# A change to a kernel

A Trainium2 kernel in raw Bass. Each change is traced through the code before it is run; then its result is given, and at the end why.

## The inputs

The reference program's inputs, by name, type and shape:

~~~text
x: float32 [6250, 128]
src: int32 [200000]
dst: int32 [200000]
edge_attr_3: float32 [200000, 3]
edge_type_50: int32 [200000]
edge_weight: float32 [200000]
L0_gnn_bases: float32 [4, 128, 128]
L0_gnn_comps: float32 [50, 4]
L0_gnn_alpha: float32 [50, 1]
L1_gnn_W_up0: float32 [32, 32]
L1_gnn_W_up1: float32 [32, 32]
L1_gnn_mlp_w0: float32 [8, 64]
L1_gnn_mlp_b0: float32 [64]
L1_gnn_mlp_w1: float32 [64, 64]
L1_gnn_mlp_b1: float32 [64]
L1_gnn_mlp_w2: float32 [64, 128]
L1_gnn_mlp_b2: float32 [128]
L1_gnn_W_out0: float32 [64, 32]
L1_gnn_W_out1: float32 [64, 32]
~~~

## The kernel

This version passes the check below. Parts that the changes do not touch are left out, as marked.

~~~python
import numpy as np
import concourse.bass as bass
import concourse.mybir as mybir
from contextlib import ExitStack
F32, BF16, I32 = mybir.dt.float32, mybir.dt.bfloat16, mybir.dt.int32
ALU = mybir.AluOpType
ACT = mybir.ActivationFunctionType
AXX = mybir.AxisListType.X
P = 128
D = 128
NODES = 6250
NT = -(-NODES // P) + 1
NPAD = NT * P
EDGES = 200000
TPS = 4
RING = 8
GROUPS = 16
TILES = 1568
PASSES = TILES // (TPS * RING)
STEPS = TILES // TPS
BLOCKS = 13
COLS = BLOCKS * P
WIN = P // 4
LEAD = 8
QUARTER = STEPS // 4
STEP_EDGES = TPS * P
ACCS = 2 * TPS
SLOTS = 5
FIRST = 6
EARLY = 8
PAD_NODE = NODES
NB = 4
NREL = 50
CENTERS = 8
HID = 64
MUL = 32
GSLOT = 4
GSLOT0 = 2
CHUNK = 16
NCH = TILES // CHUNK
ADD_LEAD = 2
EPS = 1e-5
DB = 5
SQ3 = 3.0 ** 0.5
def build(nc, a, out):
    ctx = ExitStack()
    with ctx:
        def sb(name, shape, dt=F32):
            return ctx.enter_context(nc.sbuf_tensor(name, shape, dt))
        def ps(name, shape, dt=F32):
            return ctx.enter_context(nc.psum_tensor(name, shape, dt))
        def sem(name):
            return ctx.enter_context(nc.semaphore(name))
        def dram(name, shape):
            return nc.dram_tensor(name, shape, F32, kind="Internal").ap()
        ytab = dram("ytab", [NPAD, NB * D])
        xtab = dram("xtab", [NPAD, D])
# ... lines 58 to 61 left out
        arena = sb("arena", [P, 12800])
        emb = arena
        rows_i = arena[:, 0:BLOCKS * 5 * P].bitcast(I32)
        src_rows = rows_i[:, 0:BLOCKS * P].rearrange("q (j e) -> q j e", j=BLOCKS)
        dst_rows = rows_i[:, BLOCKS * P:2 * BLOCKS * P].rearrange("q (j e) -> q j e", j=BLOCKS)
        attr_rows = arena[:, 2 * BLOCKS * P:5 * BLOCKS * P].rearrange("q (j e) -> q j e", j=BLOCKS)
        TY0 = BLOCKS * 5 * P
        typ = arena[0:64, TY0:TY0 + 2 * CHUNK * P].bitcast(I32).rearrange("q (b e) -> q b e", b=2)
        accin = arena[:, 0:2 * ACCS * DB * D].rearrange("p (b r x) -> p b r x", b=2, r=ACCS)
        coef_mem = sb("coef_mem", [P, COLS * NB])
        coef = coef_mem[:, :].rearrange("p (t b) -> p t b", b=NB)
        mid = coef_mem[:, 0:2 * TPS * 2 * D].rearrange("p (s i x) -> p s i x", s=2, i=TPS)
        M0 = 2 * TPS * 2 * D
        hid0 = coef_mem[:, M0:M0 + 256]
        hid1 = coef_mem[:, M0 + 256:M0 + 512]
# ... lines 77 to 81 left out
        gat1 = gmem[:, 0:GSLOT * TPS * D].rearrange("p (s i x) -> p s i x", s=GSLOT, i=TPS)
        OH = 2 * CHUNK * P
# ... lines 84 to 99 left out
        above = coef_mem[:, M0 + 1664:M0 + 1920]
# ... lines 101 to 146 left out
        bank = [ps(f"bank{i}", [P, 512]) for i in range(8)]
# ... lines 148 to 170 left out
        h_done, h_turned, hT_out, node_mm, node_ev = (sem(k) for k in ("h_done", "h_turned", "hT_out", "node_mm", "node_ev"))
        st_tab = [sem(f"st_tab{n}") for n in range(SLOTS)]
        ld_acc = [sem("ld_acc0"), sem("ld_acc1")]
        acc_used, x_done = sem("acc_used"), sem("x_done")
# ... lines 175 to 178 left out
        emb_ld, emb_ld2, emb_b, emb_v, emb_a, emb_ok = (sem(k) for k in ("emb_ld", "emb_ld2", "emb_b", "emb_v", "emb_a", "emb_ok"))
# ... lines 180 to 184 left out
        COUNTS = {
# ... lines 186 to 190 left out
        K = {}
# ... lines 192 to 194 left out
        added = {"f0": added0, "g0": added0, "f1": added1, "g1": added1}
        got0, got1 = [sem(f"got0_{i}") for i in range(GSLOT0)], [sem(f"got1_{i}") for i in range(GSLOT)]
        got = {"g0": got0, "f1": got1, "g1": got1}
        win_in = [sem(f"win_in{i}") for i in range(TPS)]
        mids_own = [sem(f"mids_own{n}") for n in range(4)]
        MORE = {"pe": [chunk_mm, node_mm, rows_turned, h_turned, fold_t, fold_mm, coef_mm], "act": [hT_out, node_ev, coef_out, fold_c, emb_a, emb_ok, rows_kept],
                "dve": [x_done, acc_used, hots, typ_hots, emb_b, emb_v, sliced, unit_ok], "pool": [], "sp": []}
        def start(eng, who):
            for k, v in COUNTS.items():
                for n in v.get(who, "").split():
                    eng.sem_inc(K[f"f{k}"][n], LEAD)
            for s in MORE[who]:
                eng.sem_inc(s, LEAD)
            if who == "sp":
                for s in st_tab:
                    eng.sem_inc(s, 16 * LEAD)
        def steps(j, n):
            return j * RING + (n + LEAD)
        def hold(eng):
            eng.wait_ge(padded, 1)
        def window_flag(eng):
            eng.wait_ge(flag_ok, 1)
            return eng.value_load(flags[0:1, 0:1], min_val=0, max_val=8)
# ... lines 218 to 222 left out
        TYPES = CHUNK * P
        LASTTYPES = EDGES - (NCH - 1) * TYPES
        @block.sync
        def _(sp):
# ... lines 227 to 246 left out
            for q in range(GROUPS // 2):
                for h in range(2):
                    r = 2 * CENTERS * q + CENTERS * h
                    sp.dma_start(w_m0[r:r + CENTERS, q, HID * h:HID * (h + 1)], a["L1_gnn_mlp_w0"]).then_inc(ld_w0, 16)
            for h in range(2):
                r = slice(HID * h, HID * (h + 1))
# ... lines 253 to 260 left out
            for acc, w in [(x, D) for x in acc0] + [(acc1, 2 * D)]:
                k = NPAD * w // P // 800
                sp.dma_start(acc.rearrange("(p r) d -> p (r d)", p=P).rearrange("p (k x) -> p k x", k=k),
                             zero[:, :].unsqueeze(1).to_broadcast([P, k, 800])).then_inc(zeroed, 16)
            def types(b, e0, n=TYPES):
                sp.dma_start(typ[:, b, 0:n], a["edge_type_50"].rearrange("(o e) -> o e", o=1)[:, bass.ds(e0, n)].to_broadcast([64, n])).then_inc(ld_typ[b], 16)
            types(0, 0)
            types(1, TYPES)
            def tables(tab, w):
                with sp.Fori(0, NT // (2 * SLOTS)) as t:
                    for m in range(2 * SLOTS):
                        sp.wait_ge(node_ev, t * (2 * SLOTS) + (m + 1 + LEAD))
                        sp.dma_start(tab[bass.ds(t * (2 * SLOTS * P) + m * P, P), :], node_out[:, m % SLOTS, 0:w]).then_inc(st_tab[m % SLOTS], 16)
            tables(ytab, NB * D)
            flag = window_flag(sp)
            for b in range(SLOTS):
                sp.wait_ge(st_tab[b], 16 * (NT // SLOTS + LEAD))
            rows = ytab.rearrange("n (b d) -> (n b) d", b=NB)
            with sp.If(flag == 0):
                F = K["f0"]
                def window(j, q):
                    node = sp.value_load(base_row[0:1, bass.ds(j * RING + q, 1)], min_val=0, max_val=PAD_NODE)
                    sp.wait_ge(F["summed"], steps(j, q - TPS + 1))
                    sp.dma_start(win[:, q % TPS, :], rows[bass.ds(node * NB, P), :]).then_inc(win_in[q % TPS], 16)
                def one_pass(j, loads):
                    for q in range(RING):
                        window(j, q)
                        if q % 4 == 3 and q // 4 < len(loads):
                            b = q // 4
                            sp.wait_ge(F["hot_ok"], steps(j, q + 1))
                            types(b, *loads[b])
                with sp.Fori(0, PASSES - 2) as j:
                    one_pass(j, [(j * (2 * TYPES) + 2 * TYPES, TYPES), (j * (2 * TYPES) + 3 * TYPES, TYPES)])
                one_pass(PASSES - 2, [((NCH - 2) * TYPES, TYPES), ((NCH - 1) * TYPES, LASTTYPES)])
                one_pass(PASSES - 1, [(0, TYPES)])
                sp.wait_ge(F["hot_ok"], STEPS + 2 + LEAD)
                for i in range(ACCS):
                    sp.wait_ge(added["f0"][i], 16 * (STEPS // 2 + ADD_LEAD))
            with sp.Else():
                with sp.Fori(1, NCH // 2 - 1) as c:
                    for b in range(2):
                        sp.wait_ge(typ_hots, c * 2 + (b - 1 + LEAD))
                        types(b, c * (2 * TYPES) + b * TYPES)
                sp.wait_ge(typ_hots, NCH - 3 + LEAD)
# ... lines 305 to 308 left out
                for i in range(ACCS):
                    sp.wait_ge(added["g0"][i], 16 * (STEPS // 2 + ADD_LEAD))
            sp.sem_inc(layer_done[0], 1)
            def bring(k, b):
                for r in range(ACCS):
                    sp.dma_start(accin[:, b, r, :].rearrange("p (t d) -> p t d", t=DB),
                                 acc0[r][bass.ds(k * (DB * P), DB * P), :].rearrange("(t p) d -> p t d", p=P)).then_inc(ld_acc[b], 16)
            def store_block(k, b):
                for m in range(DB):
                    sp.wait_ge(node_ev, k * DB + (NT + m + 1 + LEAD))
                    sp.dma_start(xtab[bass.ds(k * (DB * P) + m * P, P), :], node_out[:, m, 0:D]).then_inc(st_tab[m], 16)
            def bring_next(k, b):
                sp.wait_ge(acc_used, k + (LEAD - 1))
                bring(k, b)
            BLK = NT // DB
# ... lines 324 to 326 left out
            with sp.Fori(0, BLK // 2 - 2) as k:
                for b in range(2):
                    bring_next(k * 2 + (b + 3), 1 - b)
                    store_block(k * 2 + b, b)
            bring_next(BLK - 1, 1)
            store_block(BLK - 4, 0)
            def emb_rows(c, m):
                r = 2 * CENTERS * (m // 2 * 4 + c) + CENTERS * (m % 2)
                return slice(r, r + CENTERS)
            def weights(p0, p1, done):
                for g in range(GROUPS):
                    c, m = g // 4, g % 4
                    e0, n = c * QUARTER * STEP_EDGES, min(p1, PASSES - (c == 3))
                    w = a["edge_weight"][e0 + p0 * 1024:e0 + n * 1024].rearrange("(j m e) -> m j e", m=4, e=256)
                    sp.dma_start(emb[emb_rows(c, m), p0 * 256:n * 256].rearrange("p (j e) -> p j e", e=256),
                                 w[m:m + 1].to_broadcast([CENTERS, n - p0, 256])).then_inc(done, 16)
            sp.wait_ge(acc_used, NT // DB + LEAD)
            weights(0, EARLY, emb_ld)
            for k in range(BLK - 3, BLK):
                store_block(k, k % 2)
            weights(EARLY, PASSES, emb_ld2)
            for m in range(2):
                e0 = EDGES // 1024 * 1024 + m * 256
                n = min(256, EDGES - e0)
                sp.dma_start(emb[emb_rows(3, m), (PASSES - 1) * 256:(PASSES - 1) * 256 + n],
                             a["edge_weight"].rearrange("(o e) -> o e", o=1)[:, e0:e0 + n].to_broadcast([CENTERS, n])).then_inc(emb_ld2, 16)
            with sp.If(flag == 0):
                sp.wait_ge(added["f1"][0], 16 * (QUARTER + ADD_LEAD))
                sp.wait_ge(K["f1"]["w_mm"], STEPS + 2 + LEAD)
            with sp.Else():
                sp.wait_ge(added["g1"][0], 16 * (TILES + ADD_LEAD))
                sp.wait_ge(K["g1"]["w_mm"], STEPS + 1 + LEAD)
            sp.sem_inc(layer_done[1], 1)
            for k in range(NT // DB):
# ... lines 361 to 370 left out
        def _(pool):
            start(pool, "pool")
            IX = bass.IndirectOffsetOnAxis
            def gather(k, tab, gat, slots, j, s):
                pool.wait_ge(K[k]["staged"], steps(j, s + 1))
                pool.sem_inc(K[k]["let_go"], 1)
                for i in range(TPS):
                    pool.indirect_dma_start(gat[:, s % slots, i, :], None, tab, IX(ap=gidx[:, s % RING, i:i + 1], axis=0)).then_inc(got[k][s % slots], 16)
            def add_step(k, j, q):
                S = K[k]
                pool.wait_ge(S["sidx_ok"], steps(j, q + 1))
                pool.wait_ge(S["sum_ok"], steps(j, q + 1))
                for i in range(TPS):
                    n = q % 2 * TPS + i
                    pool.wait_ge(added[k][n], j * (16 * RING // 2) + 16 * (q // 2 + ADD_LEAD))
                    pool.sem_inc(S["out_free" if i == TPS - 1 else "let_go"], 1)
                    pool.indirect_dma_start(acc0[n], IX(ap=sidx[:, q % TPS, i:i + 1], axis=0),
                                            sum_out0[:, q % TPS, i, :], None, compute_op=ALU.add).then_inc(added[k][n], 16)
            done = [0]
            def link(ins):
                done[0] += 1
                ins.then_inc(pool_own, 1)
                pool.wait_ge(pool_own, done[0])
            G_ = nc.gpsimd
# ... lines 395 to 404 left out
            pool.wait_ge(ld_w, 16 * 21)
            pool.wait_ge(ld_w0, 16 * GROUPS)
            link(G_.tensor_scalar(w_up[:, :], w_up[:, :], MUL ** -0.5, None, ALU.mult))
            link(G_.tensor_scalar(w_m0[:, :, :], w_m0[:, :, :], CENTERS ** 0.5, None, ALU.mult))
# ... lines 409 to 421 left out
            pool.wait_ge(wprep, 1)
            pool.wait_ge(zeroed, 16 * (ACCS + 1))
            for acc, s in zip(acc0 + [acc1], added0 + added1):
                for n in range(ADD_LEAD):
                    r = (NT - 1) * P + n * WIN
                    pool.dma_start(acc[r:r + WIN, 0:D], zero[0:WIN, 0:D]).then_inc(s, 16)
            flag = window_flag(pool)
            with pool.If(flag == 0):
                with pool.Fori(0, PASSES) as j:
                    for q in range(RING):
                        add_step("f0", j, q)
            with pool.Else():
                G = K["g0"]
                for b in range(SLOTS):
                    pool.wait_ge(st_tab[b], 16 * (NT // SLOTS + LEAD))
                pool.wait_ge(layer_in, 1)
                for s in range(GSLOT0 - 1):
                    gather("g0", ytab, gat0, GSLOT0, 0, s)
# ... lines 440 to 444 left out
                for n in range(GSLOT0):
                    pool.wait_ge(got["g0"][n], 16 * TPS * (STEPS // GSLOT0 + (n < GSLOT0 - 1)))
            pool.sem_inc(pool_done[0], 1)
            for b in range(SLOTS):
                pool.wait_ge(st_tab[b], 16 * (2 * (NT // SLOTS) + LEAD))
            with pool.If(flag == 0):
                F = K["f1"]
                for s in range(GSLOT - 1):
                    gather("f1", xtab, gat1, GSLOT, 0, s)
                with pool.Fori(0, PASSES) as j:
                    for q in range(RING):
                        pool.wait_ge(F["mids_ok"], steps(j, q))
                        gather("f1", xtab, gat1, GSLOT, j, q + GSLOT - 1)
                        if q % 4 == 3:
                            h = q // 4
                            pool.wait_ge(F["sum_ok"], j * 2 + (h + 1 + LEAD))
                            pool.wait_ge(added["f1"][0], j * 32 + 16 * (h + ADD_LEAD))
                            pool.sem_inc(F["let_go"], 1)
                            pool.indirect_dma_start(acc1, IX(ap=fidx[:, h:h + 1], axis=0), sum_out[:, h, 0, :], None,
                                                    compute_op=ALU.add).then_inc(added["f1"][0], 16)
                for n in range(GSLOT):
                    pool.wait_ge(got["f1"][n], 16 * TPS * (STEPS // GSLOT + (n < GSLOT - 1)))
            with pool.Else():
                G = K["g1"]
                for s in range(GSLOT - 1):
                    gather("g1", xtab, gat1, GSLOT, 0, s)
                with pool.Fori(0, PASSES) as j:
                    for q in range(RING):
# ... lines 473 to 476 left out
                        for i in range(TPS):
                            pool.wait_ge(added["g1"][0], j * (16 * RING * TPS) + 16 * (q * TPS + i + ADD_LEAD))
                            pool.sem_inc(G["let_go"], 1)
                            pool.indirect_dma_start(acc1, IX(ap=sidx[:, q % TPS, i:i + 1], axis=0), sum_out[:, q % 2, i, :], None,
                                                    compute_op=ALU.add).then_inc(added["g1"][0], 16)
                        pool.wait_ge(added["g1"][0], j * (16 * RING * TPS) + 16 * ((q + 1) * TPS + ADD_LEAD))
                        pool.sem_inc(G["out_free"], 1)
                for n in range(GSLOT):
                    pool.wait_ge(got["g1"][n], 16 * TPS * (STEPS // GSLOT + (n < GSLOT - 1)))
            pool.sem_inc(pool_done[1], 1)
        @block.scalar
        def _(act):
            start(act, "act")
            C = nc.scalar.copy
# ... lines 491 to 497 left out
            def roots(v, n):
                act.wait_ge(vec_done, n)
                nc.scalar.activation(v, v, ACT.Sqrt).then_inc(root_done, 1)
# ... lines 501 to 520 left out
            def node_rows(base, w):
                def scales(k, b):
                    r = slice(b * DB, (b + 1) * DB)
                    act.wait_ge(blk_var, k + 1)
                    nc.scalar.activation(rstd[:, r], rstd[:, r], ACT.Sqrt).then_inc(blk_root, 1)
                    hold(act)
                    act.wait_ge(blk_ok, k + 1)
                def norm(t, m):
                    n, i = t * (2 * SLOTS) + m, m % (2 * DB)
                    if m % DB == 0:
                        scales(t * 2 + m // DB, m // DB % 2)
                    hold(act)
                    act.wait_ge(h_turned, n + (LEAD - 1))
                    nc.scalar.activation(hrow[:, m % 2, :], xn[:, bass.ds(n, 1), :].rearrange("p o d -> p (o d)"), ACT.Relu,
                                         bias=nbias[:, i:i + 1], scale=rstd[:, i:i + 1]).then_inc(h_done, 1)
                def turned_copy(n, b):
                    act.wait_ge(node_mm, n + (base - 1 + LEAD))
                    act.wait_ge(h_turned, n + (1 + LEAD))
                    C(hrowT[:, b, :], bank[6 + b][:, 0:P]).then_inc(hT_out, 1)
                def evict(t, m):
                    act.wait_ge(node_mm, t * (2 * SLOTS) + (base + m + 1 + LEAD))
                    act.wait_ge(st_tab[m % SLOTS], t * 32 + 16 * (base // SLOTS + m // SLOTS + LEAD))
                    C(node_out[:, m % SLOTS, 0:w], bank[4 + m % 2][:, 0:w]).then_inc(node_ev, 1)
                def three(t, m, ahead=2):
                    if ahead > 1:
                        norm(t, m + 2)
                    if ahead > 0:
                        turned_copy(t * (2 * SLOTS) + (m + 1), 1 - m % 2)
                    evict(t, m)
                norm(0, 0)
                norm(0, 1)
                turned_copy(0, 0)
                with act.Fori(0, NT // (2 * SLOTS) - 1) as t:
                    for m in range(2 * SLOTS):
                        three(t, m)
                for m in range(2 * SLOTS):
                    three(NT // (2 * SLOTS) - 1, m, min(2, 2 * SLOTS - 1 - m))
            def unit_roots(j):
                act.wait_ge(unit_sq, j + 1)
                nc.scalar.activation(ulen[:, :], ulen[:, :], ACT.Sqrt).then_inc(unit_root, 1)
            flag = window_flag(act)
            with act.If(flag == 0):
                F = K["f0"]
# ... lines 564 to 573 left out
            with act.Else():
# ... lines 575 to 580 left out
                G = K["g0"]
                with act.Fori(0, PASSES) as j:
                    for q in range(RING):
                        if q == 4:
                            unit_roots(j)
                        hold(act)
                        act.wait_ge(got["g0"][q % GSLOT0], j * (16 * TPS * RING // GSLOT0) + 16 * TPS * (q // GSLOT0 + 1))
                        for i in range(TPS):
                            for b in range(NB):
                                g = gat0[:, q % GSLOT0, i, b * D:(b + 1) * D]
                                last = nc.scalar.mul(g, g, coef_mem[:, bass.ds(j * (RING * TPS * NB) + (q * TPS + i) * NB + b, 1)])
                        last.then_inc(G["scaled"], 1)
                        act.wait_ge(G["summed"], steps(j, q + 1))
                        act.wait_ge(G["out_free"], steps(j, q - 1))
                        C(sum_out0[:, q % TPS, :, :], bank[q % 2][:, :].rearrange("p (i x) -> p i x", i=TPS)).then_inc(G["sum_ok"], 1)
            act.wait_ge(layer_done[0], 1)
            act.wait_ge(pool_done[0], 1)
            node_rows(NT, D)
            def radial(p):
                w = emb[:, bass.ds(p * 256, 256)]
                hold(act)
                act.wait_ge(emb_v, p + (1 + LEAD))
                nc.scalar.activation(w, w, ACT.Square, bias=pcol[:, 4:5], scale=float(CENTERS - 1)).then_inc(emb_a, 1)
                hold(act)
                act.wait_ge(emb_a, p + (1 + LEAD))
                nc.scalar.activation(w, w, ACT.Exp, scale=-0.5).then_inc(emb_ok, 1)
            def mlp(S, j, n):
                act.wait_ge(S["h0_mm"], steps(j, n))
                nc.scalar.activation(hid0, bank[6][:, 0:256], ACT.Silu, bias=b_m[:, 0:1]).then_inc(S["h0_ok"], 1)
                act.wait_ge(S["h1_mm"], steps(j, n))
                nc.scalar.activation(hid1, bank[6][:, 256:512], ACT.Silu, bias=b_m[:, 1:2]).then_inc(S["h1_ok"], 1)
            with act.If(flag == 0):
                F = K["f1"]
                radial(0)
                mlp(F, 0, 1)
                mlp(F, 0, 2)
                act.wait_ge(added["f1"][0], 16 * ADD_LEAD)
                with act.Fori(0, PASSES) as j:
                    for q in range(RING):
                        if q == 4:
                            radial(j + 1)
                        mlp(F, j, q + 3)
                        if q % 4 == 3:
                            h = q // 4
                            act.wait_ge(F["summed"], steps(j, q + 1))
                            act.wait_ge(added["f1"][0], j * 32 + 16 * (h - 1 + ADD_LEAD))
                            C(sum_out[:, h, 0, :], bank[h][:, 0:2 * D]).then_inc(F["sum_ok"], 1)
            with act.Else():
                G = K["g1"]
                radial(0)
                mlp(G, 0, 1)
                with act.Fori(0, PASSES) as j:
                    for q in range(RING):
                        if q == 4:
                            radial(j + 1)
                        mlp(G, j, q + 2)
# ... lines 637 to 647 left out
        def _(dve):
            start(dve, "dve")
            own = [0]
            def link(ins):
                own[0] += 1
                ins.then_inc(dve_own, 1)
                dve.wait_ge(dve_own, own[0])
            V = nc.vector
# ... lines 656 to 688 left out
            def degree_hots(c0, c1):
                with dve.Fori(c0, c1) as c:
                    for b in range(2):
                        t0 = c * (2 * CHUNK) + b * CHUNK
                        hold(dve)
                        dve.wait_ge(chunk_mm, c * 2 + (b - 1 + LEAD))
                        V.tensor_tensor(lo_hot[:, b, :, :], iota_rep, lo[:, bass.ds(t0, CHUNK)].unsqueeze(1).to_broadcast([P, P, CHUNK]), ALU.is_equal)
                        V.tensor_tensor(hi_hot[:, b, :, :], iota_rep[:, 0:NT, :], hi[:, bass.ds(t0, CHUNK)].unsqueeze(1).to_broadcast([P, NT, CHUNK]),
                                        ALU.is_equal).then_inc(hots, 1)
# ... lines 698 to 716 left out
            V.tensor_scalar(dpos[:, :], bank[2][:, 0:NT], 0.0, None, ALU.is_gt)
            V.tensor_scalar(dinv[:, :], bank[2][:, 0:NT], 1.0, None, ALU.max).then_inc(vec_done, 1)
            dve.wait_ge(root_done, 2)
            link(V.reciprocal(dinv[:, :], dinv[:, :]))
            V.tensor_tensor(dinv[:, :], dinv[:, :], dpos[:, :], ALU.mult).then_inc(scale_done, 1)
            dve.wait_ge(rows_kept, NT + LEAD)
            def slices(t0, t1):
                with dve.Fori(t0, t1) as t:
                    for b in range(2):
                        hold(dve)
                        dve.wait_ge(node_mm, t * 2 + (b - 1 + LEAD))
                        V.tensor_copy(hrowT[:, b, :], hT_all[:, bass.ds(t * (2 * P) + b * P, P)]).then_inc(sliced, 1)
            slices(0, NT // 2 - 5)
            dve.wait_ge(windows_ok, 1)
            MX, MN = ALU.max, ALU.min
# ... lines 732 to 734 left out
            V.tensor_scalar(ext[:, 1:3], ext[:, 1:3], -1.0, None, ALU.mult).then_inc(ext_ok, 1)
            dve.wait_ge(ext_mm, 1)
            link(V.tensor_reduce(ext_t[0:3, 0:1], bank[0][0:3, 0:P], AXX, MX))
            V.tensor_scalar(ext_t[0:3, 1:2], ext_t[0:3, 0:1], pcol[0:3, 6:7], None, ALU.is_gt).then_inc(viol_ok, 1)
            dve.wait_ge(viol_mm, 1)
            V.tensor_copy(flags[0:1, 0:1], bank[1][0:1, 0:1]).then_inc(flag_ok, 1)
            slices(NT // 2 - 5, NT // 2)
            dve.wait_ge(ld_w, 16 * 21)
            link(V.tensor_scalar(table[:, :], table[:, :], alpha[:, 0:1], None, ALU.mult))
            flag = window_flag(dve)
            def unit_squares(j):
                hold(dve)
                dve.wait_ge(unit_ok, j + LEAD)
                v = edge[:, bass.ds(j * (RING * TPS), RING * TPS), 2:5]
                V.tensor_tensor(usq[:, :, :], v, v, ALU.mult).then_inc(unit_own[0], 1)
                dve.wait_ge(unit_own[0], j + 1)
                V.tensor_reduce(ulen[:, :], usq[:, :, :], AXX, ALU.add).then_inc(unit_own[1], 1)
                dve.wait_ge(unit_own[1], j + 1)
                V.tensor_scalar(ulen[:, :], ulen[:, :], 1.3e-35, None, ALU.max).then_inc(unit_sq, 1)
            def unit_vectors(j):
                dve.wait_ge(unit_root, j + 1)
                V.tensor_scalar(ulen[:, :], ulen[:, :], 1e-12, None, ALU.add).then_inc(unit_own[2], 1)
                dve.wait_ge(unit_own[2], j + 1)
                V.reciprocal(ulen[:, :], ulen[:, :]).then_inc(unit_own[3], 1)
                hold(dve)
                dve.wait_ge(unit_own[3], j + 1)
                v = edge[:, bass.ds(j * (RING * TPS), RING * TPS), 2:5]
                V.tensor_tensor(v, v, ulen[:, :].unsqueeze(2).to_broadcast([P, RING * TPS, 3]), ALU.mult).then_inc(unit_ok, 1)
            def same_rows(k, j, q):
                S, L = K[k], int(k[1])
                dve.wait_ge(S["spread"], steps(j, q + 1))
                V.tensor_tensor(same[:, q % 2, :, :], bank[2][:, :].rearrange("p (i x) -> p i x", i=TPS),
                                st_edge[:, q % RING, :, L:L + 1].to_broadcast([P, TPS, P]), ALU.is_equal).then_inc(S["same_ok"], 1)
            def scatter_rows(k, j, q):
                S, L = K[k], int(k[1])
                dve.wait_ge(S["sidx_ok"], steps(j, q))
                dve.wait_ge(S["ranked"], steps(j, q + 1))
                V.tensor_scalar(dupd[:, :], bank[3][:, TPS * (q % 2):TPS * (q % 2) + TPS], pcol[:, 2:3], pcol[:, 3:4], ALU.is_gt, ALU.mult).then_inc(S["tmp_ok"], 1)
                dve.wait_ge(S["tmp_ok"], steps(j, q + 1))
                V.tensor_tensor(sidx[:, q % TPS, :], dupd[:, :], st_edge[:, q % RING, :, L], ALU.max).then_inc(S["sidx_ok"], 1)
            def stage0(k, j, s, rows):
                c0 = j * (RING * TPS) + s * TPS
                last = V.tensor_copy(st_edge[:, s % RING, :, 0:2], edge[:, bass.ds(c0, TPS), 0:2])
                if rows:
                    last = V.tensor_copy(gidx[:, s % RING, :], edge[:, bass.ds(c0, TPS), 1])
                last.then_inc(K[k]["staged"], 1)
            def stage1(k, j, s):
                q = s % RING
                c0 = (j + s // RING) * (2 * TPS) + (q % 4 * QUARTER + q // 4) * TPS
                V.tensor_copy(st_edge[:, q, :, :], edge[:, bass.ds(c0, TPS), :])
                last = V.tensor_copy(gidx[:, q, :], edge[:, bass.ds(c0, TPS), 0])
                last.then_inc(K[k]["staged"], 1)
# ... lines 787 to 808 left out
                V.tensor_tensor(m[:, :, MUL:2 * MUL], w[:, :, 3 * MUL:], vsum[:, :, 1, :], ALU.mult).then_inc(S["mids_ok"], 1)
            with dve.If(flag == 0):
                F = K["f0"]
                def hot(j, s):
                    b = (s // 4) % 2
                    if s % 4 == 0 or isinstance(j, int):
                        dve.wait_ge(ld_typ[b], (j + s // 8) * 16 + 16)
                    dve.wait_ge(F["coef_mm"], steps(j, s - 1))
                    V.tensor_scalar(thot[:, s % 2, :], typ[:, b, (s % 4) * TPS * P:(s % 4 + 1) * TPS * P], pcol[0:64, 0:1], None, ALU.is_equal).then_inc(F["hot_ok"], 1)
                def near_rows(j, s):
                    V.tensor_tensor(near[:, s % 2, :, :], iota[:, 0:WIN].unsqueeze(1).to_broadcast([P, TPS, WIN]),
                                    edge[:, bass.ds(j * (RING * TPS) + s * TPS, TPS), 5:6].to_broadcast([P, TPS, WIN]), ALU.is_equal).then_inc(F["near_ok"], 1)
                def edge_weights(j, s):
                    dve.wait_ge(F["near_ok"], steps(j, s + 1))
                    dve.wait_ge(F["coef_mm"], steps(j, s + 1))
                    cf = bank[6 + s % 2][:, 0:TPS * NB].rearrange("p (i b) -> p i b", b=NB)
                    V.tensor_tensor(wedge[:, s % 2, :, :].rearrange("p i (n b) -> p i n b", b=NB),
                                    near[:, s % 2, :, :].unsqueeze(3).to_broadcast([P, TPS, WIN, NB]),
                                    cf.unsqueeze(2).to_broadcast([P, TPS, WIN, NB]), ALU.mult).then_inc(F["le_ok"], 1)
# ... lines 828 to 851 left out
            with dve.Else():
                G = K["g0"]
# ... lines 854 to 873 left out
                        hold(dve)
                        dve.wait_ge(G["summed"], steps(j, q))
                        stage0("g0", j, q + GSLOT0, True)
                        same_rows("g0", j, q + 1)
                        dve.wait_ge(G["out_free"], steps(j, q))
                        scatter_rows("g0", j, q + 1)
            dve.wait_ge(layer_done[0], 1)
            dve.wait_ge(unit_ok, PASSES + LEAD)
            with dve.Fori(0, NT // DB // 2) as k:
                for b in range(2):
                    kk = k * 2 + b
                    dve.wait_ge(ld_acc[b], k * (16 * ACCS) + 16 * ACCS)
                    w = accin[:, b, :, :]
                    for n, half in enumerate((4, 2, 1)):
                        V.tensor_tensor(w[:, 0:half, :], w[:, 0:half, :], w[:, half:2 * half, :], ALU.add).then_inc(blk[n], 1)
                        dve.wait_ge(blk[n], kk + 1)
                    w3 = w[:, 0, :].rearrange("p (t d) -> p t d", t=DB)
                    V.tensor_tensor(w3, w3, dinv[:, bass.ds(kk * DB, DB)].unsqueeze(2).to_broadcast([P, DB, D]), ALU.mult).then_inc(blk[3], 1)
                    dve.wait_ge(blk[3], kk + 1)
                    xb = xn[:, bass.ds(kk * DB, DB), :]
                    V.tensor_tensor(xb, xb, w3, ALU.add).then_inc(acc_used, 1)
                    dve.wait_ge(acc_used, kk + (1 + LEAD))
                    dve.sem_inc(carried, 1)
                    r = slice(b * DB, (b + 1) * DB)
# ... lines 898 to 906 left out
                    dve.wait_ge(blk[6], kk + 1)
                    V.scalar_tensor_tensor(var[:, r], gap[:, r], D / 4.0, var[:, r], ALU.mult, ALU.add).then_inc(blk[7], 1)
                    dve.wait_ge(blk[7], kk + 1)
                    dve.wait_ge(h_turned, kk * DB + (LEAD - DB))
                    V.tensor_scalar(rstd[:, r], var[:, r], 1.0 / D, EPS, ALU.mult, ALU.add).then_inc(blk_var, 1)
                    dve.wait_ge(blk_root, kk + 1)
                    V.reciprocal(rstd[:, r], rstd[:, r]).then_inc(blk[8], 1)
                    dve.wait_ge(blk[8], kk + 1)
                    V.scalar_tensor_tensor(nbias[:, r], mean[:, r], -0.5, rstd[:, r], ALU.mult, ALU.mult).then_inc(blk_ok, 1)
            dve.wait_ge(blk_ok, NT // DB)
            def bounded(p):
                w = emb[:, bass.ds(p * 256, 256)]
                V.tensor_scalar(above, w, 1.0, 1e9, ALU.is_gt, ALU.mult)
                hold(dve)
                V.tensor_scalar(w, w, 0.0, 1.0, ALU.max, ALU.min).then_inc(emb_b, 1)
                hold(dve)
                dve.wait_ge(emb_b, p + (1 + LEAD))
                V.tensor_tensor(w, w, above, ALU.add).then_inc(emb_v, 1)
            dve.wait_ge(emb_ld, 16 * GROUPS)
            bounded(0)
            with dve.If(flag == 0):
                F = K["f1"]
                def near_rows1(j, s):
                    dve.wait_ge(F["staged"], steps(j, s + 1))
                    V.tensor_tensor(near1[:, s % 2, :, :], iota[:, 0:WIN].unsqueeze(1).to_broadcast([P, TPS, WIN]),
                                    st_edge[:, s % RING, :, 5:6].to_broadcast([P, TPS, WIN]), ALU.is_equal).then_inc(F["near_ok"], 1)
                for s in range(GSLOT):
                    stage1("f1", 0, s)
                near_rows1(0, 0)
                dve.wait_ge(added["f1"][0], 16 * ADD_LEAD)
                with dve.Fori(0, PASSES) as j:
                    for q in range(RING):
                        if q == 2:
                            dve.wait_ge(emb_ld2, 16 * (GROUPS + 2))
                            bounded(j + 1)
                        hold(dve)
                        dve.wait_ge(F["summed"], steps(j, q - 1))
                        dve.wait_ge(F["mids_ok"], steps(j, q))
                        stage1("f1", j, q + GSLOT)
                        if q % 4 == 0:
                            h = q // 4
                            hold(dve)
                            dve.wait_ge(added["f1"][0], j * 32 + 16 * (h - 1 + ADD_LEAD))
                            V.tensor_copy(fidx[:, h:h + 1], fidx_all[:, bass.ds(j * 2 + h, 1)])
                        mids("f1", j, q)
                        dve.wait_ge(F["summed"], steps(j, q))
                        near_rows1(j, q + 1)
            with dve.Else():
                G = K["g1"]
# ... lines 956 to 978 left out
        def _(pe):
            start(pe, "pe")
            T = nc.tensor
# ... lines 982 to 1000 left out
            def turn_row(n):
                pe.wait_ge(rows_done, n + 1)
                pe.wait_ge(rows_kept, n + LEAD)
                T.transpose(bank[6][:, 0:P], hrow[:, 0, :], ident[:, :]).then_inc(rows_turned, 1)
            T.matmul(bank[2][:, 0:NT], zero_b[:, :], zero_b[:, 0:NT], start=True, stop=False)
            def degree_chunk(c, b):
                pe.wait_ge(hots, c * 2 + (b + 1 + LEAD))
                for i in range(CHUNK):
                    last = T.matmul(bank[2][:, 0:NT], lo_hot[:, b, :, i], hi_hot[:, b, :, i], start=False, stop=False)
                last.then_inc(chunk_mm, 1)
# ... lines 1011 to 1019 left out
            def node_product(base, weights, w, extra=None):
                def turn(n, b):
                    pe.wait_ge(h_done, n + 1)
                    pe.wait_ge(hT_out, n + (LEAD - 1))
                    T.transpose(bank[6 + b][:, 0:P], hrow[:, b, :], ident[:, :]).then_inc(h_turned, 1)
                def prod(n, b):
                    pe.wait_ge(hT_out, n + (1 + LEAD))
                    pe.wait_ge(node_ev, n + (base - 1 + LEAD))
                    T.matmul(bank[4 + b][:, 0:w], hrowT[:, b, :], weights, start=True, stop=True).then_inc(node_mm, 1)
                for b in range(2):
                    turn(b, b)
                with pe.Fori(0, NT // 2 - 1) as t:
                    for b in range(2):
                        prod(t * 2 + b, b)
                        turn(t * 2 + (b + 2), b)
                for b in range(2):
                    prod(NT - 2 + b, b)
            pe.wait_ge(ld_w, 16 * 21)
            def products(t0, t1):
                with pe.Fori(t0, t1) as t:
                    for b in range(2):
                        pe.wait_ge(sliced, t * 2 + (b + 1 + LEAD))
                        pe.wait_ge(node_ev, t * 2 + (b - 1 + LEAD))
                        T.matmul(bank[4 + b][:, :], hrowT[:, b, :], bases[:, :, :].rearrange("p b d -> p (b d)"), start=True, stop=True).then_inc(node_mm, 1)
# ... lines 1044 to 1051 left out
            def spread(k, j, q):
                S, L = K[k], int(k[1])
                pe.wait_ge(S["staged"], steps(j, q + 1))
                pe.wait_ge(S["same_ok"], steps(j, q))
                for i in range(TPS):
                    last = T.transpose(bank[2][:, i * P:(i + 1) * P], st_edge[:, q % RING, i, L:L + 1].to_broadcast([P, P]), ident[:, :])
                last.then_inc(S["spread"], 1)
            def rank(k, j, q):
                S = K[k]
                pe.wait_ge(S["same_ok"], steps(j, q + 1))
                pe.wait_ge(S["sidx_ok"], steps(j, q - 1))
                for i in range(TPS):
                    last = T.matmul(bank[3][:, TPS * (q % 2) + i:TPS * (q % 2) + i + 1], same[:, q % 2, i, :], pcol[:, 1:2], start=True, stop=True)
                last.then_inc(S["ranked"], 1)
            with pe.If(flag == 0):
                F = K["f0"]
                def coefs(j, q):
                    pe.wait_ge(F["hot_ok"], steps(j, q + 1))
                    pe.wait_ge(F["le_ok"], steps(j, q - 1))
                    for i in range(TPS):
                        last = T.matmul(bank[6 + q % 2][:, NB * i:NB * (i + 1)], thot[:, q % 2, i * P:(i + 1) * P], table[:, :], start=True, stop=True)
                    last.then_inc(F["coef_mm"], 1)
# ... lines 1074 to 1094 left out
            with pe.Else():
                G = K["g0"]
# ... lines 1097 to 1114 left out
                            for b in range(NB):
                                last = T.matmul(bank[q % 2][:, i * D:(i + 1) * D], same[:, q % 2, i, :], gat0[:, q % GSLOT0, i, b * D:(b + 1) * D],
                                                start=(b == 0), stop=(b == NB - 1))
                        last.then_inc(G["summed"], 1)
            pe.wait_ge(wprep, 1)
            node_product(NT, w_up[:, :], D)
            def mlp(k, j, q, between=lambda h: None):
                S = K[k]
                if q % RING == 0:
                    pe.wait_ge(emb_ok, j + (q // RING + 1 + LEAD))
                pe.wait_ge(S["h1_ok"], steps(j, q))
                T.matmul(bank[6][:, 0:256], w_m0[:, q % RING, :], emb[:, bass.ds((j + q // RING) * 256, 256)], start=True, stop=True).then_inc(S["h0_mm"], 1)
                pe.wait_ge(S["mids_ok"], steps(j, q - 1))
                T.matmul(bank[4 + q % 2][:, :], ones_b[0:65, :], b2_parts[0:65, :, :].rearrange("o i d -> o (i d)"), start=True, stop=False)
                between(0)
                pe.wait_ge(S["h0_ok"], steps(j, q + 1))
                T.matmul(bank[6][:, 256:512], w_m1[:, :], hid0, start=True, stop=True).then_inc(S["h1_mm"], 1)
                between(1)
            def mlp_out(k, j, q):
                S = K[k]
                wb = bank[4 + q % 2]
                pe.wait_ge(S["h1_ok"], steps(j, q + 1))
                for i in range(TPS):
                    last = T.matmul(wb[:, i * P:(i + 1) * P], hid1[:, (i % 2) * P:(i % 2 + 1) * P], w_m2[:, i // 2, :], start=False, stop=(i == TPS - 1))
                last.then_inc(S["w_mm"], 1)
            with pe.If(flag == 0):
                F = K["f1"]
                def window_sums(j, q, h):
                    if h == 0:
                        pe.wait_ge(F["near_ok"], steps(j, q + 1))
                        pe.wait_ge(F["mids_ok"], steps(j, q + 1))
                        if q % 4 == 0:
                            pe.wait_ge(F["sum_ok"], j * 2 + (q // 4 - 1 + LEAD))
                    c = q % 4
                    for i in (2 * h, 2 * h + 1):
                        last = T.matmul(bank[q // 4][WIN * c:WIN * (c + 1), 0:2 * D], near1[:, q % 2, i, :], mid[:, q % 2, i, :],
                                        start=(i == 0), stop=(i == TPS - 1))
                    if h:
                        last.then_inc(F["summed"], 1)
# ... lines 1154 to 1160 left out
            with pe.Else():
                G = K["g1"]
# ... lines 1163 to 1172 left out
                        pe.wait_ge(G["mids_ok"], steps(j, q + 1))
# ... lines 1174 to 1177 left out
            def turn(k, b, t):
                n = k * (2 * DB) + (b * DB + t)
                m = (b * DB + t) % 2
                if t == 0:
                    pe.wait_ge(ld_fold[b], k * 16 + 16)
                pe.wait_ge(fold_c, n + (LEAD - 1))
                for h in range(2):
                    last = T.transpose(bank[6 + m][:, h * P:(h + 1) * P], fold_in[:, b, t, h * P:(h + 1) * P], ident[:, :])
                last.then_inc(fold_t, 1)
            def prod(k, b, t):
                n = k * (2 * DB) + (b * DB + t)
                m = (b * DB + t) % 2
                pe.wait_ge(fold_c, n + (LEAD + 1))
                pe.wait_ge(x_done, n + (LEAD - 1))
                for h in range(2):
                    last = T.matmul(bank[4 + m][:, 0:D], tT[:, m, h * P:(h + 1) * P], w_o[:, h, :], start=(h == 0), stop=(h == 1))
                last.then_inc(fold_mm, 1)
# ... lines 1195 to 1201 left out
INPUTS = ("x", "src", "dst", "edge_attr_3", "edge_type_50", "edge_weight", "L0_gnn_bases", "L0_gnn_comps",
          "L0_gnn_alpha", "L1_gnn_W_up0", "L1_gnn_W_up1", "L1_gnn_mlp_w0", "L1_gnn_mlp_b0", "L1_gnn_mlp_w1",
          "L1_gnn_mlp_b1", "L1_gnn_mlp_w2", "L1_gnn_mlp_b2", "L1_gnn_W_out0", "L1_gnn_W_out1")
def constants():
    p = np.arange(P)
    pcol = np.zeros((P, 8), np.float32)
    pcol[:, 0] = p
    pcol[:, 1] = 2.0 ** (63 - p)
    pcol[:, 2] = 2.5 * 2.0 ** (63 - p)
    pcol[:, 3] = (NT - 1) * P + p
    pcol[:, 4] = -(p % CENTERS)
    pcol[:, 5] = p % WIN
    pcol[0:3, 6] = [WIN - 1, 0, -WIN]
    return {"c_ident": np.eye(P, dtype=np.float32), "c_iota": np.tile(p.astype(np.float32), (P, 1)), "c_pcol": pcol}
def kernel(**inputs):
    import concourse.bacc as bacc
    from concourse.bass_utils import run_bass_kernel_spmd
    nc = bacc.Bacc("TRN2", target_bir_lowering=False, num_devices=1)
    arrays = {n: np.ascontiguousarray(inputs[n]) for n in INPUTS} | constants()
    aps = {n: nc.dram_tensor(f"in_{n}", v.shape, mybir.dt.from_np(v.dtype), kind="ExternalInput").ap() for n, v in arrays.items()}
    out = nc.dram_tensor("out", [NODES, D], F32, kind="ExternalOutput").ap()
    build(nc, aps, out)
    r = run_bass_kernel_spmd(nc, [{f"in_{n}": v for n, v in arrays.items()}], core_ids=[0])
    return r.results[0]["out"]
~~~

## The check

Each version is built for the chip and then run in the instruction-level simulator with its race detector on. The run must end, and the outputs must be finite and agree with the reference within bounds. A version can fail by a data race, a semaphore race, a deadlock, NaN or inf, wrong values, a read of memory that it has not written, or a refusal by the build. The simulator fills memory that was never written with NaN and refuses most reads of bytes that still belong to an earlier tile.

## Change 1, to the kernel above

~~~diff
--- before.py
+++ after.py
@@ -67,7 +67,7 @@
         attr_rows = arena[:, 2 * BLOCKS * P:5 * BLOCKS * P].rearrange("q (j e) -> q j e", j=BLOCKS)
         TY0 = BLOCKS * 5 * P
         typ = arena[0:64, TY0:TY0 + 2 * CHUNK * P].bitcast(I32).rearrange("q (b e) -> q b e", b=2)
-        accin = arena[:, 0:2 * ACCS * DB * D].rearrange("p (b r x) -> p b r x", b=2, r=ACCS)
+        accin = arena[:, EARLY * 256 + 512:EARLY * 256 + 512 + 2 * ACCS * DB * D].rearrange("p (b r x) -> p b r x", b=2, r=ACCS)
         coef_mem = sb("coef_mem", [P, COLS * NB])
         coef = coef_mem[:, :].rearrange("p (t b) -> p t b", b=NB)
         mid = coef_mem[:, 0:2 * TPS * 2 * D].rearrange("p (s i x) -> p s i x", s=2, i=TPS)
@@ -272,6 +272,17 @@
                         sp.wait_ge(node_ev, t * (2 * SLOTS) + (m + 1 + LEAD))
                         sp.dma_start(tab[bass.ds(t * (2 * SLOTS * P) + m * P, P), :], node_out[:, m % SLOTS, 0:w]).then_inc(st_tab[m % SLOTS], 16)
             tables(ytab, NB * D)
+            def emb_rows(c, m):
+                r = 2 * CENTERS * (m // 2 * 4 + c) + CENTERS * (m % 2)
+                return slice(r, r + CENTERS)
+            def weights(p0, p1, done):
+                for g in range(GROUPS):
+                    c, m = g // 4, g % 4
+                    e0, n = c * QUARTER * STEP_EDGES, min(p1, PASSES - (c == 3))
+                    w = a["edge_weight"][e0 + p0 * 1024:e0 + n * 1024].rearrange("(j m e) -> m j e", m=4, e=256)
+                    sp.dma_start(emb[emb_rows(c, m), p0 * 256:n * 256].rearrange("p (j e) -> p j e", e=256),
+                                 w[m:m + 1].to_broadcast([CENTERS, n - p0, 256])).then_inc(done, 16)
+            weights(0, EARLY, emb_ld)
             flag = window_flag(sp)
             for b in range(SLOTS):
                 sp.wait_ge(st_tab[b], 16 * (NT // SLOTS + LEAD))
@@ -295,7 +306,7 @@
                 one_pass(PASSES - 1, [(0, TYPES)])
                 sp.wait_ge(F["hot_ok"], STEPS + 2 + LEAD)
                 for i in range(ACCS):
-                    sp.wait_ge(added["f0"][i], 16 * (STEPS // 2 + ADD_LEAD))
+                    sp.wait_ge(added["f0"][i], 16 * (STEPS // 2 + ADD_LEAD - i // TPS))
             with sp.Else():
                 with sp.Fori(1, NCH // 2 - 1) as c:
                     for b in range(2):
@@ -330,20 +341,9 @@
                     store_block(k * 2 + b, b)
             bring_next(BLK - 1, 1)
             store_block(BLK - 4, 0)
-            def emb_rows(c, m):
-                r = 2 * CENTERS * (m // 2 * 4 + c) + CENTERS * (m % 2)
-                return slice(r, r + CENTERS)
-            def weights(p0, p1, done):
-                for g in range(GROUPS):
-                    c, m = g // 4, g % 4
-                    e0, n = c * QUARTER * STEP_EDGES, min(p1, PASSES - (c == 3))
-                    w = a["edge_weight"][e0 + p0 * 1024:e0 + n * 1024].rearrange("(j m e) -> m j e", m=4, e=256)
-                    sp.dma_start(emb[emb_rows(c, m), p0 * 256:n * 256].rearrange("p (j e) -> p j e", e=256),
-                                 w[m:m + 1].to_broadcast([CENTERS, n - p0, 256])).then_inc(done, 16)
-            sp.wait_ge(acc_used, NT // DB + LEAD)
-            weights(0, EARLY, emb_ld)
             for k in range(BLK - 3, BLK):
                 store_block(k, k % 2)
+            sp.wait_ge(acc_used, NT // DB + LEAD)
             weights(EARLY, PASSES, emb_ld2)
             for m in range(2):
                 e0 = EDGES // 1024 * 1024 + m * 256
@@ -427,9 +427,11 @@
                     pool.dma_start(acc[r:r + WIN, 0:D], zero[0:WIN, 0:D]).then_inc(s, 16)
             flag = window_flag(pool)
             with pool.If(flag == 0):
-                with pool.Fori(0, PASSES) as j:
+                with pool.Fori(0, PASSES - 1) as j:
                     for q in range(RING):
                         add_step("f0", j, q)
+                for q in range(RING - 1):
+                    add_step("f0", PASSES - 1, q)
             with pool.Else():
                 G = K["g0"]
                 for b in range(SLOTS):
@@ -449,12 +451,11 @@
                 pool.wait_ge(st_tab[b], 16 * (2 * (NT // SLOTS) + LEAD))
             with pool.If(flag == 0):
                 F = K["f1"]
-                for s in range(GSLOT - 1):
-                    gather("f1", xtab, gat1, GSLOT, 0, s)
-                with pool.Fori(0, PASSES) as j:
-                    for q in range(RING):
-                        pool.wait_ge(F["mids_ok"], steps(j, q))
-                        gather("f1", xtab, gat1, GSLOT, j, q + GSLOT - 1)
+                def one_pass(j, last):
+                    for q in range(RING):
+                        if not last or q + GSLOT - 1 < RING:
+                            pool.wait_ge(F["mids_ok"], steps(j, q))
+                            gather("f1", xtab, gat1, GSLOT, j, q + GSLOT - 1)
                         if q % 4 == 3:
                             h = q // 4
                             pool.wait_ge(F["sum_ok"], j * 2 + (h + 1 + LEAD))
@@ -462,8 +463,11 @@
                             pool.sem_inc(F["let_go"], 1)
                             pool.indirect_dma_start(acc1, IX(ap=fidx[:, h:h + 1], axis=0), sum_out[:, h, 0, :], None,
                                                     compute_op=ALU.add).then_inc(added["f1"][0], 16)
-                for n in range(GSLOT):
-                    pool.wait_ge(got["f1"][n], 16 * TPS * (STEPS // GSLOT + (n < GSLOT - 1)))
+                for s in range(GSLOT - 1):
+                    gather("f1", xtab, gat1, GSLOT, 0, s)
+                with pool.Fori(0, PASSES - 1) as j:
+                    one_pass(j, False)
+                one_pass(PASSES - 1, True)
             with pool.Else():
                 G = K["g1"]
                 for s in range(GSLOT - 1):
@@ -595,7 +599,6 @@
                         C(sum_out0[:, q % TPS, :, :], bank[q % 2][:, :].rearrange("p (i x) -> p i x", i=TPS)).then_inc(G["sum_ok"], 1)
             act.wait_ge(layer_done[0], 1)
             act.wait_ge(pool_done[0], 1)
-            node_rows(NT, D)
             def radial(p):
                 w = emb[:, bass.ds(p * 256, 256)]
                 hold(act)
@@ -604,6 +607,8 @@
                 hold(act)
                 act.wait_ge(emb_a, p + (1 + LEAD))
                 nc.scalar.activation(w, w, ACT.Exp, scale=-0.5).then_inc(emb_ok, 1)
+            radial(0)
+            node_rows(NT, D)
             def mlp(S, j, n):
                 act.wait_ge(S["h0_mm"], steps(j, n))
                 nc.scalar.activation(hid0, bank[6][:, 0:256], ACT.Silu, bias=b_m[:, 0:1]).then_inc(S["h0_ok"], 1)
@@ -611,7 +616,6 @@
                 nc.scalar.activation(hid1, bank[6][:, 256:512], ACT.Silu, bias=b_m[:, 1:2]).then_inc(S["h1_ok"], 1)
             with act.If(flag == 0):
                 F = K["f1"]
-                radial(0)
                 mlp(F, 0, 1)
                 mlp(F, 0, 2)
                 act.wait_ge(added["f1"][0], 16 * ADD_LEAD)
@@ -627,7 +631,6 @@
                             C(sum_out[:, h, 0, :], bank[h][:, 0:2 * D]).then_inc(F["sum_ok"], 1)
             with act.Else():
                 G = K["g1"]
-                radial(0)
                 mlp(G, 0, 1)
                 with act.Fori(0, PASSES) as j:
                     for q in range(RING):
@@ -738,10 +741,10 @@
             V.tensor_scalar(ext_t[0:3, 1:2], ext_t[0:3, 0:1], pcol[0:3, 6:7], None, ALU.is_gt).then_inc(viol_ok, 1)
             dve.wait_ge(viol_mm, 1)
             V.tensor_copy(flags[0:1, 0:1], bank[1][0:1, 0:1]).then_inc(flag_ok, 1)
-            slices(NT // 2 - 5, NT // 2)
             dve.wait_ge(ld_w, 16 * 21)
             link(V.tensor_scalar(table[:, :], table[:, :], alpha[:, 0:1], None, ALU.mult))
             flag = window_flag(dve)
+            slices(NT // 2 - 5, NT // 2)
             def unit_squares(j):
                 hold(dve)
                 dve.wait_ge(unit_ok, j + LEAD)
@@ -877,6 +880,16 @@
                         same_rows("g0", j, q + 1)
                         dve.wait_ge(G["out_free"], steps(j, q))
                         scatter_rows("g0", j, q + 1)
+            def bounded(p):
+                w = emb[:, bass.ds(p * 256, 256)]
+                V.tensor_scalar(above, w, 1.0, 1e9, ALU.is_gt, ALU.mult)
+                hold(dve)
+                V.tensor_scalar(w, w, 0.0, 1.0, ALU.max, ALU.min).then_inc(emb_b, 1)
+                hold(dve)
+                dve.wait_ge(emb_b, p + (1 + LEAD))
+                V.tensor_tensor(w, w, above, ALU.add).then_inc(emb_v, 1)
+            dve.wait_ge(emb_ld, 16 * GROUPS)
+            bounded(0)
             dve.wait_ge(layer_done[0], 1)
             dve.wait_ge(unit_ok, PASSES + LEAD)
             with dve.Fori(0, NT // DB // 2) as k:
@@ -914,16 +927,6 @@
                     dve.wait_ge(blk[8], kk + 1)
                     V.scalar_tensor_tensor(nbias[:, r], mean[:, r], -0.5, rstd[:, r], ALU.mult, ALU.mult).then_inc(blk_ok, 1)
             dve.wait_ge(blk_ok, NT // DB)
-            def bounded(p):
-                w = emb[:, bass.ds(p * 256, 256)]
-                V.tensor_scalar(above, w, 1.0, 1e9, ALU.is_gt, ALU.mult)
-                hold(dve)
-                V.tensor_scalar(w, w, 0.0, 1.0, ALU.max, ALU.min).then_inc(emb_b, 1)
-                hold(dve)
-                dve.wait_ge(emb_b, p + (1 + LEAD))
-                V.tensor_tensor(w, w, above, ALU.add).then_inc(emb_v, 1)
-            dve.wait_ge(emb_ld, 16 * GROUPS)
-            bounded(0)
             with dve.If(flag == 0):
                 F = K["f1"]
                 def near_rows1(j, s):
~~~

### Trace

1. The diff, in order.
 - `accin` moves from columns 0.. of `arena` to column `EARLY * 256 + 512`.
 - SP: `emb_rows`, `weights` and `weights(0, EARLY, emb_ld)` move up to just after `tables(ytab, ...)`.
 - SP: the `added["f0"][i]` wait drops by `16 * (i // TPS)`.
 - SP: `acc_used` wait now follows the last three `store_block` calls.
 - Pool f0: the last step's `add_step` is dropped.
 - Pool f1: gathers past the last step and the closing `got["f1"]` waits are dropped; `one_pass(j, last)` is new.
 - ACT: `radial(0)` goes before `node_rows(NT, D)`, out of both branches.
 - DVE: the last `slices` follows the `table` scaling and `window_flag`.
 - DVE: `bounded(0)` goes before the `layer_done[0]` wait.

2. `accin` extent. The size is 2*8*5*128 = 10240 columns and the start is 8*256+512 = 2560, so it ends at 12800, exactly the width of `arena`. The early weights occupy columns 0..2047, so they never meet `accin`. No memory grows.

3. `accin` against `typ`. `TY0` = 13*5*128 = 8320; half 0 is 8320..10367 and half 1 is 10368..12415. The old `accin` ended at 10240 and touched only half 0; now both halves are covered. Can a `bring` land while half 1 is read or loaded? In f0 SP waits `F["hot_ok"]` for `STEPS + 2 + LEAD`, which covers every `hot`, each behind its `ld_typ[b]`. In g0 the closing type loads are in left-out lines; the printed `added["g0"]` waits depend through sums and scaling on coefficients made from those types. The first `bring` calls are left out; the others wait on `acc_used`, later than layer 0. Closed as far as the lines show.

4. Early weights into columns 0..2047. `emb_rows` gives r = 16*(m//2*4+c)+8*(m%2), which covers all 128 partitions in 16 blocks of 8. Those columns held `src_rows` (0..1663) and part of `dst_rows`. Is any reader of them still running? SP has passed `node_ev` up to 50+LEAD in `tables`; each `node_ev` follows `node_mm`, hence `sliced`, and DVE's slices follow the degree work and `rows_kept`. The instructions reading the rows are left out; the degree one-hots need the edge rows already converted, so the printed chain points to their completion. For the DMA shape, n = min(8, 49 or 48) = 8, eight blocks of 256 per partition, and `emb_ld` reaches 16*16, the number DVE waits for.

5. Late weights. `weights(EARLY, PASSES, emb_ld2)` writes 2048..12543, over `accin`. The wait `acc_used >= NT // DB + LEAD` still precedes it, and `acc_used` is raised by the last operation that needs `w3`. The three `store_block` calls now before that wait need `node_ev`, from ACT and PE, which need `blk_ok` and no late weight. No cycle appears.
 Columns with no weights (pass 48 for part of c = 3, and 12544..12799 for pass 49) are still read by `bounded`. Now `accin` sums lie there, finite ones; `bounded` clamps them to [0,1] and may add 1e9, whose `Exp` after `Square` with scale -0.5 is 0. Those lanes of pass 48 are padding edges, so their values reach only pad nodes; pass 49 lies past the last step, so no sum takes it.

6. Skipped step in f0. Step 391 holds tiles 1564..1567, edges 200192 and up, while `EDGES` is 200000. `stage0` takes tiles in linear order, so the step is all padding and no real sum is lost. Counters: step 391 is odd and uses n = 4..7. Those semaphores get 195 adds plus `ADD_LEAD` 2 = 197 units; SP waits for 196+2-1 = 197. For n = 0..3 it waits for 198, and 196 adds come. This matches.

7. Does anyone wait for the lost `out_free`? It ends at 391+8 = 399. The printed g0 waits peak at `steps(48, 7)` = 399. The f0 waits of ACT and DVE are partly left out; the same form is met exactly, since a need for 400 would ask for a next step's slot beyond 392. Python int `j` = 48 works in `steps` and in the `added` wait: for q = 6, 48*64+16*5.
 ACT's copy of step 391 into `sum_out0` now has no reader. Can a later writer meet it? The later writers of `sum_out` in f1 are ACT's own copies into `sum_out[:, h, 0, :]`, columns 0..255 and 1024..1279, while step 391 fills columns 1536..2047. PE's later bank writes wait on `h_done`, which rests on DVE's `blk_ok` and on ACT, so the bank readers of step 391 are past.

8. f1 gathers. Three are issued up front (steps 0..2). Passes 0..47 issue 3..386, and the last pass issues q = 0..4, steps 387..391. Total 392, so each `got1` slot gets 98 steps, all that real `mids` can need; mids' own wait is partly left out. The removed Pool waits covered gathers of 392..394, which no longer exist. Are all remaining gathers waited for by somebody? The sums at h = 1 of the last pass require mids of step 391, which consume the gathered rows, and Pool waits `sum_ok` for them. DVE still stages up to 395; with no Pool reader those `gidx` writes meet only finished gathers: step 395 uses slot 3, last gathered for 387, and `mids_ok` for earlier steps is waited.

9. `radial(0)` early on ACT. It waits `emb_v >= 1 + LEAD`, raised by `bounded(0)`, which DVE now issues before waiting for `layer_done[0]`; `emb_ld` comes from SP before its layer loop. No engine waits backward. It rewrites columns 0..255, below 2560, so `bring` cannot disturb them. PE's `mlp` still waits `emb_ok`; the sequence of `emb_a` and `emb_ok` counts is unchanged.

10. `above` in `coef_mem`. M0 = 2048, so it is columns 3712..3967. In g0 these are coefficients of passes 29..30; does ACT still read them when DVE has left the loop? DVE's last trip waits `G["summed"]` at `steps(48, 7)`, and those PE sums rest on scaled rows, so ACT is in the last pass, columns 6144 and up. Closed for g0. In f0 the use of `coef_mem`, if any, is in left-out alias lines; this is the one place where dropping the `layer_done[0]` order matters and cannot be checked.
 The first `tensor_scalar` into `above` precedes the operation raising `emb_b`, which the last one awaits, so the internal order on DVE holds.

11. `slices` after `window_flag` on DVE. `flag_ok` was raised by DVE's own earlier copy, and `table` needs `ld_w`, loaded independently. PE's products wait on `sliced` a little later, and SP's and ACT's `flag` use is unaffected. `link` counts stay consecutive because `slices` does not use `own`.

12. Weighing. Counts balance at 197 and 98, the regions separate at 2560, and no wait lacks its increment. The riskiest access is `above` being written before `layer_done[0]`, closed in g0 by the `summed` wait and open in f0 only through unseen aliases. Next is `accin` over `typ` half 1, closed by `hot_ok` at `STEPS + 2 + LEAD`. The forecast is that the version passes.

Verdict before the run: it passes the check (chance of passing: 80 in 100).

### Result

The version failed with a data race.

~~~text
PsumBankConflict: PSUM bank conflict (core 0): Activation READ(bank4) and the earlier PE WRITE(bank4) both use PSUM bank 4, partitions 0-31, and nothing orders them: the earlier instruction is PE instruction #9700 and engine Activation is only synchronized with PE instructions through #9697.
Prior Instruction I-7508 :  PE Matmult wait:S[mids_ok_l1]>=7 out=[dt.float32@bank4_set:[[512, 128], [1, 512]]] in=[dt.bfloat16@b2_parts_set:[[512, 65], [1, 512]], dt.bfloat16@ones_b_set:[[128, 65], [1, 128]]] start_tensor_calc=True stop_tensor_calc=False tile_size=(128, 128) tile_position=(0, 0) 
Current Instruction I-4360 : ACT TensorCopy wait:S[st_tab3]>=432 out=[dt.float32@gmem_set+1536:[[4096, 128], [1, 128]]] in=[dt.float32@bank4_set:[[512, 128], [1, 128]]]  update:S[node_ev]++1
~~~

## Trying a fix

Activation's read is `evict` at t = 4, m = 8: `st_tab3` is awaited at 128 + 16 * (10 + 1 + 8) = 432, so it copies row 48 from bank 4. PE's write is the bank 4 matmul of `mlp` at q = 0, with `mids_ok_l1` >= 7. ACT knows PE only through #9697, not #9700. Before the change `radial(0)` followed `node_rows(NT, D)`, so PE's `emb_ok` wait also covered every `evict`. Moving it ahead removed that cover; the last `prod` waits for `node_ev` only through row 47. Rows 48 and 49 leave banks 4 and 5 exposed. PE must await all 2 * NT evictions plus LEAD. One wait after `node_product` serves both banks and both branches, and keeps `radial(0)` early.

~~~diff
--- before.py
+++ after.py
@@ -1122,4 +1122,5 @@
             pe.wait_ge(wprep, 1)
             node_product(NT, w_up[:, :], D)
+            pe.wait_ge(node_ev, 2 * NT + LEAD)
             def mlp(k, j, q, between=lambda h: None):
                 S = K[k]
~~~

The count reaches 50 + 50 + 8 = 108 exactly at ACT's last `evict`, so banks 4 and 5 are free before either `mlp` starts. Those evictions need finished products and SP's earlier stores, none of which waits for layer 1 on PE, so no cycle forms. The remaining risk is a later fault hidden by this one, in the shortened gathers or in left-out aliases; the printed counts for both balance, so passing is likely. Chance of passing: 84 in 100.

The patched version passed the check.

The run confirms that the wait on `node_ev` closes the reported conflict and shows no second fault; the patched version was not run on a chip. It cures the fault and keeps `radial(0)` early. "Rows 48 and 49 leave banks 4 and 5 exposed" is false of bank 5: PE's q = 0 call first awaits `h0_ok` at 9. So "must await all" overstates: 2 * NT + LEAD - 1 suffices. The first `mlp` matmul, into bank 6, is now held behind the evictions too, though it need not be; a wait just before the bank 4 matmul would leave it free.

## Why change 1 failed

A PE write to a PSUM bank has to be ordered after ACT's last read of it, where the two share a quadrant. Before the change, `emb_ok` at 1 + LEAD gave that order. On a chip the matmul's `start=True` can replace product rows bound for `xtab`, and the Trainium skill's page on PSUM says that a TensorE write meeting a ScalarE read in one bank and quadrant raises an error and corrupts the read. The rule comes from the message and that page.

The trace in hindsight. Step 9 went wrong. It says "PE's `mlp` still waits `emb_ok`" and checks only that the counts still match, though the diff moves the producer of that semaphore ahead of `node_rows(NT, D)` on ACT. Listing PE's waits after `node_product` would have shown it: `h1_ok` at 8 and `mids_ok` at 7 are met by the start value LEAD, `emb_ok` is now early, and the last `prod` needs `node_ev` at only 106 of 108. The list that gives `h1_ok` and `mids_ok` their start value, and PE's calls of `mlp`, stand in left-out lines; the message shows the bank 4 matmul with its wait for `mids_ok_l1` at 7.

Step 7 holds for the readers it names: PE runs in order, so its bank writes from the first `turn` on are behind a wait on `h_done`, and step 391's readers are past. That wait says nothing of the later evictions in `node_rows`. Step 12 therefore ranked the wrong access as riskiest. The arithmetic of steps 2, 6 and 10 recounts correctly.

To carry over. When a semaphore's producer is moved earlier on an in-order engine, list the work it used to follow there, and check whether any waiter relied on that work being finished, PSUM bank reuse included.
